# A change to a kernel

A Trainium2 kernel in Tile for eight cores. Each change is traced through the code before it is run; then its result is given, and at the end why.

## The inputs

From the reference program:

~~~python
kernel_name = 'mk_seq_postln_d2_jaxref_r8_389827'
~~~

The reference program's inputs, by name, type and shape, before any split over the cores:

~~~text
L0_attn_x: bfloat16 [8, 256, 128]
L0_attn_wave_w: bfloat16 [16, 128]
L0_attn_wave_b: bfloat16 [16]
L0_attn_kernel_w: bfloat16 [512, 128]
L0_attn_kernel_b: bfloat16 [512]
L0_attn_out_w: bfloat16 [128, 128]
L0_ffn_ln_g: bfloat16 [128]
L0_ffn_ln_b: bfloat16 [128]
L0_ffn_abel_w: bfloat16 [128, 128]
L0_ffn_abel_b: bfloat16 [128]
L0_ffn_gate_w_moe: bfloat16 [128, 8]
L0_ffn_gate_b_moe: bfloat16 [8]
L0_ffn_w1: bfloat16 [8, 128, 512]
L0_ffn_b1: bfloat16 [8, 512]
L0_ffn_w2: bfloat16 [8, 512, 128]
L0_ffn_b2: bfloat16 [8, 128]
L0_ffn_gens: bfloat16 [3, 128, 128]
L0_ffn_mix_w: bfloat16 [256, 1]
L0_ffn_mix_b: bfloat16 [1]
L1_attn_qkv_w: bfloat16 [384, 128]
L1_attn_qkv_b: bfloat16 [384]
L1_attn_proj_w: bfloat16 [128, 128]
L1_attn_proj_b: bfloat16 [128]
L1_ffn_Wg: bfloat16 [128, 8]
L1_ffn_W1: bfloat16 [8, 128, 256]
L1_ffn_W2: bfloat16 [8, 128, 256]
L1_ffn_W3: bfloat16 [8, 256, 128]
~~~

## The kernel

This version passes the check below. Parts that the changes do not touch are left out, as marked.

~~~python
import numpy as np
import ml_dtypes
import concourse.bass as bass
from concourse import mybir
F32 = mybir.dt.float32
F16 = mybir.dt.float16
BF = mybir.dt.bfloat16
I16 = mybir.dt.int16
U32 = mybir.dt.uint32
ALU = mybir.AluOpType
ACT = mybir.ActivationFunctionType
AX = mybir.AxisListType
EPS = 1e-5
SQ = 6
def input_shard_spec():
    return {"L0_attn_x": (("core_a", "core_b", "hbm"), None, None)}
def _tables():
    p = np.arange(128)
    rho = p % 8
    eye = np.eye(128, dtype=np.float32)
    cols = []
    cols.append(-np.stack([p, p + 128], 1).astype(np.float32))
    cols.append(rho[:, None].astype(np.float32))
    le = np.stack([(rho <= s) for s in range(7)], 1).astype(np.float32)
    eq = -np.stack([(rho == s) for s in range(8)], 1).astype(np.float32)
    cols += [le, eq]
    cols.append(np.tile(np.arange(8, dtype=np.float32), (128, 1)))
    cols.append(-np.stack([(p // 16 == h) for h in range(8)], 1).astype(np.float32))
    cols.append(np.full((128, 2), -0.5, np.float32))
    cols.append(np.full((128, 1), 32.0, np.float32))
    cols.append(-np.stack([(p % 32) // 8 == 1, (p % 32) // 8 == 2], 1).astype(np.float32))
    c32 = np.concatenate(cols, 1)
    J = np.zeros((96, 8, 8, 32), np.float32)
    Jc = np.zeros((96, 8, 32), np.float32)
    Jb = np.zeros((96, 8, 64), np.float32)
    sig = np.arange(8)[:, None]
    pp = np.arange(32)[None, :]
    for part in range(3):
        for h in range(8):
            J[part * 8 + h, :, h, :] = 8 * pp + sig
            J[24 + part * 8 + h, :, h, :] = 1.0
            Jc[part * 8 + h, h, :] = 8 * pp[0]
            Jc[48 + part * 8 + h, h, :] = 1.0
            Jb[part * 8 + h, h, :] = 8 * np.arange(64)
            Jb[72 + part * 8 + h, h, :] = 1.0
    l = np.arange(256)
    Q1 = (31 - (l[None, :] // 8) == np.arange(32)[:, None]).astype(np.float32)
    b = ml_dtypes.bfloat16
    J = J.reshape(96, 4, 2, 8, 32).transpose(0, 1, 3, 2, 4)
    JJ = np.concatenate([J.reshape(96, 2048), Jc.reshape(96, 256), Jb.reshape(96, 512)], 1)
    r = np.arange(32)[:, None]
    bb = np.arange(64)[None, :]
    M = np.where(((bb <= r) | (bb >= 33 + r)) & (bb >= 1), 0.0, np.where(bb < 32, -8192.0, 8192.0))
    Q1 = np.concatenate([Q1, np.tile(M[:, None, :], (1, 8, 1)).reshape(32, 512).astype(np.float32)], 1)
    early = np.concatenate([eye.astype(b), np.ascontiguousarray(c32.astype(np.float32)).view(b)], 1)
    return np.ascontiguousarray(early), JJ.astype(b), Q1.astype(b)
def kernel(tc, ins, outs):
    nc = tc.nc
# ... lines 59 to 62 left out
    q1d = nc.inline_tensor(q1n, name="tabq")
    with (
        tc.sbuf_pool(name="wt", bufs=1) as wp,
        tc.sbuf_pool(name="act", bufs=6) as ap_,
        tc.sbuf_pool(name="wk", bufs=3) as wk,
        tc.psum_pool(name="pa", bufs=4) as pA,
# ... lines 69 to 71 left out
    ):
        def A_(shape, dt, name):
            return pA.tile(shape, dt, name=name, tag="A")
        def B_(shape, dt, name):
            return pB.tile(shape, dt, name=name, tag="B")
        def R_(shape, dt, name):
            return pR.tile(shape, dt, name=name, tag="R")
        def C_(shape, dt, name):
            return pC.tile(shape, dt, name=name, tag="C")
        V, S, P, T = nc.vector, nc.scalar, nc.gpsimd, nc.tensor
        def W(shape, dt, name):
            return wp.tile(shape, dt, name=name)
        ones = W([128, 256], BF, "ones")
        V.memset(ones[:], 1.0)
        tl = W([1, 2], F32, "tl")
        S.activation(tl[:, 0:1], ones[0:1, 0:1], ACT.Gelu)
        early = W([128, en.shape[1]], BF, "early")
        nc.scalar.dma_start(out=early, in_=ed[:, :])
# ... lines 90 to 93 left out
        nc.scalar.dma_start(out=wvb[0:1, :], in_=ins["L0_attn_wave_b"][:].rearrange("(a c) -> a c", a=1))
        xb = W([128, 2, 128], BF, "xb")
        nc.sync.dma_start(out=xb[:], in_=ins["L0_attn_x"][0].rearrange("(t p) c -> p t c", p=128))
        kwn = W([128, 4, 128], BF, "kwn")
        nc.sync.dma_start(out=kwn[:], in_=ins["L0_attn_kernel_w"].rearrange("(r p) c -> p r c", p=128))
# ... lines 99 to 102 left out
        nc.sync.dma_start(out=kbn[:], in_=bass.AP(tensor=kb.tensor, offset=0, ap=[[1, 32], [64, 8], [1, 33]]))
        jt = W([96, 2816], BF, "jt")
        nc.sync.dma_start(out=jt[:, 2048:2816], in_=jd[:, 2048:2816])
        nc.sync.dma_start(out=jt[:, 0:2048], in_=jd[:, 0:2048])
        gns = W([128, 3, 128], BF, "gns")
        nc.sync.dma_start(out=gns[:], in_=ins["L0_ffn_gens"].rearrange("g a b -> a g b"))
# ... lines 109 to 123 left out
        c32 = early[:, 128:].bitcast(F32)
        eye16 = W([128, 128], F16, "eye16")
        S.copy(out=eye16[:], in_=eye)
        e32t = W([128, 128], F32, "e32t")
        S.copy(out=e32t[:], in_=eye)
        eye32 = e32t[:]
        o = 0
# ... lines 131 to 138 left out
        lom = c32[:, o + 37:o + 39]
        dle = W([128, 7, 128], F16, "dle")
        deq = W([128, 8, 128], F16, "deq")
        P.tensor_mul(dle[:], eye.unsqueeze(1).to_broadcast([128, 7, 128]), mle.unsqueeze(2).to_broadcast([128, 7, 128]))
        P.tensor_mul(deq[:], eye.unsqueeze(1).to_broadcast([128, 8, 128]), meq.unsqueeze(2).to_broadcast([128, 8, 128]))
        gate = W([128, 8], BF, "gate")
        nc.sync.dma_start(out=gate[:], in_=ins["L0_ffn_gate_w_moe"][:, :])
# ... lines 146 to 180 left out
        P.tensor_copy(out=gate32[:], in_=gate[:])
        wg32 = W([128, 8], F32, "wg32")
        P.tensor_copy(out=wg32[:], in_=wg[:])
        lng32 = W([128, 2], F32, "lng32")
        P.tensor_copy(out=lng32[:], in_=lng[:])
        mixb32 = W([128, 1], F32, "mixb32")
        P.tensor_scalar(out=mixb32[:], in0=mixb[:], scalar1=0.5, scalar2=1.0, op0=ALU.mult, op1=ALU.mult)
# ... lines 188 to 194 left out
        V.tensor_copy(out=xT[:], in_=pt[:])
# ... lines 196 to 202 left out
        V.tensor_copy(out=wvT[:], in_=pt[:])
# ... lines 204 to 208 left out
        def rot_steps():
# ... lines 210 to 216 left out
            gnT = wk.tile([128, 3, 128], BF, name="gnT", tag="gnT")
# ... lines 218 to 221 left out
            for k in range(6, 1, -1):
                gk = wk.tile([128, 3, 128], F16, name="gk", tag="gk")
# ... lines 224 to 229 left out
                if k > 2:
                    w16 = wk.tile([128, 3, 128], F16, name="ew", tag="ew")
                    S.copy(out=w16[:], in_=pe[:])
                    if k == 4:
                        yield
            ex = wk.tile([128, 3, 128], F32, name="ex", tag="ex")
            V.tensor_add(ex[:], pe[:], ga[:])
            yield
            for s in range(SQ + 1):
                e16 = wk.tile([128, 3, 128], F16, name="e16", tag="ew")
                S.copy(out=e16[:], in_=ex[:])
                pf = R_([128, 3, 128], F16, "pf")
                for g in range(3):
                    T.transpose(pf[:, g], e16[:, g], eye16[:])
                eT = wk.tile([128, 3, 128], F16, name="eT", tag="gk")
                S.copy(out=eT[:], in_=pf[:])
                if s == SQ:
                    break
                pe = R_([128, 3, 128], F32, "pe")
                for g in range(3):
                    T.matmul(pe[:, g], lhsT=eT[:, g], rhs=e16[:, g], start=True, stop=True)
                ex2 = wk.tile([128, 3, 128], F32, name="ex", tag="ex")
                V.scalar_tensor_tensor(out=ex2[:], in0=ex[:], scalar=2.0, in1=pe[:], op0=ALU.mult, op1=ALU.add)
                ex = ex2
                yield
            yield
            pe = R_([128, 128], F32, "pe")
            T.matmul(pe[:], lhsT=eT[:, 0], rhs=e16[:, 1], start=True, stop=True)
            f32_ = wk.tile([128, 128], F32, name="f32_", tag="df")
            P.tensor_add(f32_[:], ex[:, 0], ex[:, 1])
            f2 = wk.tile([128, 128], F32, name="f2", tag="xnp")
            V.tensor_add(f2[:], f32_[:], pe[:])
            f16_ = wk.tile([128, 128], F16, name="f16_", tag="ew")
            S.copy(out=f16_[:], in_=f2[:])
            pf = R_([128, 128], F16, "pf")
            T.transpose(pf[:], f16_[:], eye16[:])
            fT = wk.tile([128, 128], F16, name="fT", tag="gk")
            S.copy(out=fT[:], in_=pf[:])
            yield
            pe = R_([128, 128], F32, "pe")
            T.matmul(pe[:], lhsT=fT[:], rhs=e16[:, 2], start=True, stop=True)
            f3 = wk.tile([128, 128], F32, name="f3", tag="df")
# ... lines 272 to 274 left out
            yield
            pf = R_([128, 128], F32, "pf")
            T.transpose(pf[:], rot[:, 0:128], eye32)
            rotT = W([128, 128], F32, "rotT")
            S.copy(out=rotT[:], in_=pf[:])
            pe = R_([128, 1], F32, "pe")
            T.matmul(pe[:], lhsT=rotT[:], rhs=mwn32[:], start=True, stop=True)
            S.copy(out=rot[:, 128:129], in_=pe[:])
        th0 = W([128, 2, 8], F32, "th0")
        th1 = W([128, 2, 8], F32, "th1")
        S.activation(th0[:], pw[:, :, 0::2], ACT.Tanh, scale=0.5)
        S.activation(th1[:], pw[:, :, 1::2], ACT.Tanh)
        kwT = W([128, 8, 64], BF, "kwT")
        pt = B_([128, 4, 128], BF, "pt")
        for r in range(4):
            T.transpose(pt[:, r], kwn[:, r], eye)
        S.copy(out=kwT[:].rearrange("c h b -> c (h b)"), in_=pt[:].rearrange("c a b -> c (a b)"))
        kwd = W([128, 8, 64], F16, "kwd")
        V.memset(kwd[:, :, 0:1], 0.0)
# ... lines 294 to 298 left out
        xoE = W([16, 128], F16, "xoE")
        ka = W([128, 2, 8, 33], F16, "ka")
        dk = W([128, 2, 8, 32], F16, "dk")
        ndk = W([128, 2, 8, 32], F16, "ndk")
        def prep_pk(t):
            pk = (A_ if t == 0 else B_)([128, 8, 33], F32, "pk")
            for qi in range(16):
                q = 16 * t + qi
                T.matmul(pk[:], lhsT=xm[:, q], rhs=kwT[:, :, 31 - q:64 - q], start=(qi == 0), stop=False)
            T.matmul(pk[:], lhsT=q1[:, 128 * t:128 * t + 128], rhs=kbn[:], start=False, stop=True)
            S.copy(out=ka[:, t], in_=pk[:])
            V.tensor_copy(out=kab[:, t], in_=pk[:, :, 0::32])
            V.tensor_sub(dk[:, t], ka[:, t, :, 1:33], ka[:, t, :, 0:32])
        fr = W([128, 2, 8], F32, "fr")
        V.tensor_scalar(out=fr[:], in0=th0[:], scalar1=7.5, scalar2=8.5, op0=ALU.mult, op1=ALU.add)
        vv = W([128, 2, 4, 8], F32, "vv")
        V.reciprocal(out=vv[:, :, 0, :], in_=fr[:])
        t15 = W([128, 2, 8], F32, "t15")
        V.tensor_scalar(out=t15[:], in0=th1[:], scalar1=-1.0, scalar2=15.5, op0=ALU.mult, op1=ALU.add)
        for t in range(2):
            V.scalar_tensor_tensor(out=vv[:, t, 1, :], in0=vv[:, t, 0, :], scalar=nlc[:, t:t + 1], in1=t15[:, t, :], op0=ALU.mult, op1=ALU.add)
        V.scalar_tensor_tensor(out=vv[:, :, 2, :], in0=vv[:, :, 0, :], scalar=rho, in1=vv[:, :, 1, :], op0=ALU.mult, op1=ALU.add)
        t16 = W([128, 2, 8], F32, "t16")
        V.tensor_scalar(out=t16[:], in0=t15[:], scalar1=0.5 - 2.0 ** -18, scalar2=None, op0=ALU.add)
        V.scalar_tensor_tensor(out=vv[:, :, 3, :], in0=vv[:, :, 0, :], scalar=-256.0, in1=t16[:], op0=ALU.mult, op1=ALU.add)
        ss = W([128, 2, 4, 3, 8], BF, "ss")
        r1 = W([128, 2, 4, 8], F32, "r1")
        V.tensor_copy(out=ss[:, :, :, 0, :], in_=vv[:])
        V.tensor_sub(r1[:], vv[:], ss[:, :, :, 0, :])
        V.tensor_copy(out=ss[:, :, :, 1, :], in_=r1[:])
        V.tensor_sub(ss[:, :, :, 2, :], r1[:], ss[:, :, :, 1, :])
        xo = W([128, 2, 8, 128], F16, "xo")
        rs_it = rot_steps()
        def rstep(n=1):
            for _ in range(n):
                next(rs_it, None)
        def prep_xo():
            for k in range(2):
                for hh in range(2):
                    px = A_([128, 512], F32, "px")
                    T.matmul(px[:], lhsT=xTr[:, 4 * k:4 * k + 4, :].rearrange("c s p -> c (s p)"), rhs=owx[:, 4 * hh:4 * hh + 4, :], start=True, stop=True)
                    S.copy(out=xo[:, k, 4 * hh:4 * hh + 4].rearrange("p a b -> p (a b)"), in_=px[:])
            nc.sync.dma_start(out=xoE[0:8, :], in_=xo[0:1, 0])
            nc.sync.dma_start(out=xoE[8:16, :], in_=xo[127:128, 1])
        prep_pk(0)
        sT = W([96, 256], BF, "sT")
        pt = B_([96, 256], BF, "pt")
        for t in range(2):
            T.transpose(pt[:, 128 * t:128 * t + 128], ss[:, t].rearrange("p a b c -> p (a b c)"), eye)
        S.copy(out=sT[:], in_=pt[:])
        fb = W([128, 2, 8, 64], F16, "fb")
        P.tensor_copy(out=fb[:], in_=fr[:].unsqueeze(3).to_broadcast([128, 2, 8, 64]))
        pt = B_([128, 128], BF, "pt")
        T.transpose(pt[:], own[:], eye)
        owT = W([128, 128], BF, "owT")
        S.copy(out=owT[:], in_=pt[:])
        owx = W([128, 8, 128], BF, "owx")
        xTr = W([128, 8, 32], BF, "xTr")
        S.copy(out=xTr[:], in_=xT[:].rearrange("c (p s) -> c s p", s=8))
        P.tensor_mul(owx[:], owT[:].unsqueeze(1).to_broadcast([128, 8, 128]), mhd.unsqueeze(2).to_broadcast([128, 8, 128]))
        rstep()
        kbf = W([32, 8, 64], F16, "kbf")
        P.memset(kbf[:, :, 0:1], 0.0)
        P.tensor_sub(kbf[:, :, 1:64], kbb[:, :, 0:63], kbb[:, :, 1:64])
        u2 = W([128, 2, 2, 8], F32, "u2")
        V.tensor_copy(out=u2[:, :, 0, :], in_=vv[:, :, 1, :])
        V.scalar_tensor_tensor(out=u2[:, :, 1, :], in0=vv[:, :, 0, :], scalar=255.0, in1=vv[:, :, 1, :], op0=ALU.mult, op1=ALU.add)
        n2 = W([128, 2, 2, 8], I16, "n2")
        S.activation(n2[:], u2[:], ACT.Relu)
        n2f = W([128, 2, 2, 8], F32, "n2f")
        V.tensor_scalar(out=n2f[:], in0=n2[:], scalar1=31.0, scalar2=None, op0=ALU.min)
        e2 = W([128, 2, 2, 8], F32, "e2")
        V.tensor_sub(e2[:], n2f[:], u2[:])
        cnt = W([128, 2, 2, 8], F32, "cnt")
        V.scalar_tensor_tensor(out=cnt[:, :, 0, :], in0=e2[:, :, 0, :], scalar=0.0, in1=n2f[:, :, 0, :], op0=ALU.is_lt, op1=ALU.add)
        V.scalar_tensor_tensor(out=cnt[:, :, 1, :], in0=e2[:, :, 1, :], scalar=0.0, in1=n2f[:, :, 1, :], op0=ALU.is_le, op1=ALU.add)
        V.tensor_scalar(out=cnt[:, :, 1, :], in0=cnt[:, :, 1, :], scalar1=-1.0, scalar2=32.0, op0=ALU.mult, op1=ALU.add)
        keep = W([128, 2, 2, 8], F32, "keep")
        V.tensor_scalar(out=keep[:, :, 0, :], in0=e2[:, :, 0, :], scalar1=0.0, scalar2=None, op0=ALU.is_ge)
        V.tensor_scalar(out=keep[:, :, 1, :], in0=e2[:, :, 1, :], scalar1=0.0, scalar2=None, op0=ALU.is_le)
        def prep_nd(t):
            pu = B_([128, 256], F32, "puc")
            T.matmul(pu[:], lhsT=sT[:, 128 * t:128 * t + 128], rhs=jt[:, 2048:2304], start=True, stop=True)
            ncx = wk.tile([128, 256], I16, name="ncx", tag="nt")
            S.activation(ncx[:], pu[:], ACT.Relu)
            ec = wk.tile([128, 256], F16, name="ec", tag="ee")
            V.scalar_tensor_tensor(out=ec[:], in0=ncx[:], scalar=31.0, in1=pu[:], op0=ALU.min, op1=ALU.subtract)
            V.scalar_tensor_tensor(out=ndk[:, t].rearrange("p a b -> p (a b)"), in0=ec[:], scalar=0.0,
                                   in1=dk[:, t].rearrange("p a b -> p (a b)"), op0=ALU.is_lt, op1=ALU.mult)
        def prep_edge(t):
            ts_ = slice(128 * t, 128 * t + 128)
            cn = A_([128, 512], F32, "cn")
            T.matmul(cn[:], lhsT=sT[:, ts_], rhs=jt[:, 2304:2816], start=True, stop=False)
            T.matmul(cn[:], lhsT=q1[:, ts_], rhs=q1[:, 256:768], start=False, stop=True)
            ci = wk.tile([128, 512], I16, name="ci", tag="nt")
            civ = ci[:].rearrange("p (h e b) -> p h e b", h=8, e=2)
            cnv = cn[:].rearrange("p (h e b) -> p h e b", h=8, e=2)
            S.activation(civ[:, :, 0, :], cnv[:, :, 0, :], ACT.Relu)
            S.activation(civ[:, :, 1, :], cnv[:, :, 1, :], ACT.Relu, scale=-1.0, bias=c32t)
            kd = A_([128, 8, 64], F32, "kd")
            T.matmul(kd[:], lhsT=q1[:, ts_], rhs=kbf[:], start=True, stop=False)
            T.matmul(kd[:], lhsT=xT[:, ts_], rhs=kwd[:], start=False, stop=True)
            pr = wk.tile([128, 512], F32, name="pr", tag="pr")
            V.scalar_tensor_tensor(out=pr[:], in0=ci[:], scalar=32.0, in1=kd[:].rearrange("p a b -> p (a b)"), op0=ALU.min, op1=ALU.mult)
            V.tensor_reduce(out=red[:, t], in_=pr[:].rearrange("p (h e b) -> p h e b", h=8, e=2), axis=AX.X, op=ALU.add)
            tm = wk.tile([128, 2, 8], F32, name="tm", tag="tm")
            V.tensor_mul(tm[:, 0], cnt[:, t, 0], kab[:, t, :, 0])
            V.tensor_mul(tm[:, 1], cnt[:, t, 1], kab[:, t, :, 1])
            V.scalar_tensor_tensor(out=edge[:, t, 0], in0=tm[:, 0], scalar=-1.0, in1=red[:, t, :, 0], op0=ALU.mult, op1=ALU.subtract)
            V.tensor_sub(edge[:, t, 1], red[:, t, :, 1], tm[:, 1])
            pt = B_([16, 128], F16, "pt")
            T.transpose(pt[:], edge[:, t].rearrange("p a b -> p (a b)"), eye16[:])
            V.tensor_copy(out=edT[:, ts_], in_=pt[:])
        def stage_edge(t, zp):
            T.matmul(zp, lhsT=edT[:, 128 * t:128 * t + 128], rhs=xoE[:], start=False, stop=True, skip_group_check=True)
        def ln_stats(xr, both):
            st = wk.tile([128, 6], F32, name="st", tag="st")
            mv = wk.tile([128, 2], F32, name="mv", tag="mv")
            V.bn_stats(out=st[:], in_=xr)
            V.bn_aggr(out=mv[:], in_=st[:])
            n = 2 if both else 1
            pv = wk.tile([128, 2], F32, name="pv", tag="pv")
            V.tensor_scalar(out=pv[:, 0:1], in0=mv[:, 1:2], scalar1=EPS, scalar2=None, op0=ALU.add)
            if both:
                V.tensor_scalar(out=pv[:, 1:2], in0=mv[:, 1:2], scalar1=1.0 + EPS, scalar2=EPS * EPS, op0=ALU.mult, op1=ALU.add)
            rs = wk.tile([128, 2], F32, name="rs", tag="rs")
            P.tensor_tensor(out=rs[:, 0:n], in0=pv[:, 0:n], in1=mhalf[:, 0:n], op=ALU.pow)
            return mv, rs
        x1 = W([128, 2, 128], F32, "x1")
        xn16 = W([128, 256], F16, "xn16")
        xn32 = W([128, 256], F32, "xn32")
        def stage_u(t, k):
            ts_ = slice(128 * t, 128 * t + 128)
            uu = []
            for bb in range(2):
                b = 2 * k + bb
                u_ = A_([128, 512], F32, "uu")
                T.matmul(u_[:], lhsT=sT[:, ts_], rhs=jt[:, 512 * b:512 * b + 512], start=True, stop=True)
                uu.append(u_)
            return uu
        def stage_mat(t, k, uu=None):
            ts_ = slice(128 * t, 128 * t + 128)
            am = wk.tile([128, 8, 4, 32], F16, name="am", tag="am")
            if uu is None:
                uu = stage_u(t, k)
            ww = [A_([128, 512], F32, "ww") for _ in range(2)]
            for s4 in range(4):
                s = 4 * k + s4
                wv = ww[s4 // 2][:].rearrange("p (h s q) -> p h s q", h=8, s=2)[:, :, s4 % 2, :]
                T.matmul(wv, lhsT=eye16[:], rhs=ka[:, t, :, 0:32], start=True, stop=False)
                T.matmul(wv, lhsT=(dle[:, s] if s < 7 else eye16[:]), rhs=dk[:, t], start=False, stop=False)
                T.matmul(wv, lhsT=deq[:, s], rhs=ndk[:, t], start=False, stop=True)
            nt = wk.tile([128, 1024], I16, name="nt", tag="nt")
            w16 = wk.tile([128, 1024], F16, name="w16", tag="w16")
            ee = wk.tile([128, 1024], F16, name="ee", tag="ee")
            for bb in range(2):
                sb = slice(512 * bb, 512 * bb + 512)
                S.activation(nt[:, sb], uu[bb][:], ACT.Relu)
                V.scalar_tensor_tensor(out=ee[:, sb], in0=nt[:, sb], scalar=31.0, in1=uu[bb][:], op0=ALU.min, op1=ALU.subtract)
            for bb in range(2):
                S.copy(out=w16[:, 512 * bb:512 * bb + 512], in_=ww[bb][:])
            ea = ee
            V.tensor_scalar(out=ea[:].bitcast(I16), in0=ee[:].bitcast(I16), scalar1=0x7fff, scalar2=None, op0=ALU.bitwise_and)
            dd = wk.tile([128, 2, 512], F16, name="dd", tag="dd")
            V.tensor_mul(dd[:], ea[:].rearrange("p (b x) -> p b x", b=2), fb[:, t].rearrange("p a b -> p (a b)").unsqueeze(1).to_broadcast([128, 2, 512]))
            gg = dd[:].rearrange("p b x -> p (b x)")
            V.tensor_scalar(out=gg, in0=dd[:].rearrange("p b x -> p (b x)"), scalar1=1.0, scalar2=1.0, op0=ALU.min, op1=ALU.subtract)
            V.tensor_mul(am[:].rearrange("p h (b s) q -> p b h (s q)", b=2), gg.rearrange("p (b h x) -> p b h x", b=2, h=8),
                         w16[:].rearrange("p (b h x) -> p b h x", b=2, h=8))
            return am
        def stage_z(t, k, am, zp):
            ec_ = am[:, :, 0, 0] if k == 0 else am[:, :, 3, 31]
            V.tensor_mul(ec_, ec_, keep[:, t, k])
            aps = B_([128, 8, 128], F16, "aps")
            for h in range(8):
                T.transpose(aps[:, h], am[:, h].rearrange("p s q -> p (s q)"), eye16[:])
            aT = wk.tile([128, 8, 128], F16, name="aT", tag="aT")
            S.copy(out=aT[:].rearrange("p a b -> p (a b)"), in_=aps[:].rearrange("p a b -> p (a b)"))
            for h in range(8):
                T.matmul(zp, lhsT=aT[:, h], rhs=xo[:, k, h], start=(k == 0 and h == 0), stop=False, skip_group_check=True)
        def stage_ln(t, zp):
            X_ = R_ if t == 0 else B_
            ts_ = slice(128 * t, 128 * t + 128)
            xr = wk.tile([128, 128], F32, name="xr", tag="xr")
            V.tensor_add(xr[:], zp, xb[:, t])
            mv, rs = ln_stats(xr[:], True)
            xnp = wk.tile([128, 128], F32, name="xnp", tag="xnp")
            V.tensor_scalar(out=xnp[:], in0=xr[:], scalar1=mv[:, 0:1], scalar2=rs[:, 1:2], op0=ALU.subtract, op1=ALU.mult)
            pt = X_([128, 128], F32, "pt")
            T.transpose(pt[:], xnp[:], eye32)
            V.tensor_scalar(out=xn32[:, ts_], in0=pt[:], scalar1=lng32[:, 0:1], scalar2=lng32[:, 1:2], op0=ALU.mult, op1=ALU.add)
            S.activation(xn16[:, ts_], pt[:], ACT.Identity, scale=lng32[:, 0:1], bias=lng32[:, 1:2])
            V.tensor_scalar(out=x1[:, t], in0=xr[:], scalar1=mv[:, 0:1], scalar2=rs[:, 0:1], op0=ALU.subtract, op1=ALU.mult)
        wds = [W([128, 8], F32, "wd%d" % t) for t in range(2)]
        def gating(t, xT32, g32, gb, X_=None):
            pl = (X_ or B_)([128, 8], F32, "pl")
            lg = wk.tile([128, 8], F32, name="lg", tag="lg")
            T.matmul(pl[:], lhsT=xT32[:, 128 * t:128 * t + 128], rhs=g32[:], start=True, stop=True)
            if gb is not None:
                V.tensor_add(lg[:], pl[:], gb[:])
            else:
                V.tensor_copy(out=lg[:], in_=pl[:])
            m8 = wk.tile([128, 8], F32, name="m8", tag="m8")
            i8 = wk.tile([128, 8], U32, name="i8", tag="i8")
            V.max_with_indices(m8[:], i8[:], lg[:])
            i8f = wk.tile([128, 2], F32, name="i8f", tag="i8f")
            d = wk.tile([128, 1], F32, name="d", tag="d")
            V.tensor_sub(d[:], m8[:, 0:1], m8[:, 1:2])
            th = wk.tile([128, 1], F32, name="th", tag="th")
            S.activation(th[:], d[:], ACT.Tanh, scale=0.5)
            V.tensor_copy(out=i8f[:], in_=i8[:, 0:2])
            w12 = wk.tile([128, 2], F32, name="w12", tag="w12")
            V.tensor_scalar(out=w12[:, 0:1], in0=th[:], scalar1=0.5, scalar2=0.5, op0=ALU.mult, op1=ALU.add)
            V.tensor_scalar(out=w12[:, 1:2], in0=th[:], scalar1=-0.5, scalar2=0.5, op0=ALU.mult, op1=ALU.add)
            oh = wk.tile([128, 2, 8], F32, name="oh", tag="oh")
            for j in range(2):
                V.tensor_scalar(out=oh[:, j], in0=io8, scalar1=i8f[:, j:j + 1], scalar2=w12[:, j:j + 1], op0=ALU.is_equal, op1=ALU.mult)
            V.tensor_add(wds[t][:], oh[:, 0], oh[:, 1])
        w1v = w1s[:].rearrange("c e (p k) -> c e k p", k=4)
        b1v = b1s.rearrange("c e (p k) -> c e k p", k=4)
        def up0(t, e2):
            ts_ = slice(128 * t, 128 * t + 128)
            hs = ap_.tile([128, 2, 4, 128], F16, name="hs", tag="hs")
            for ee_ in range(2):
                ph = A_([128, 512], F32, "ph")
                e = 2 * e2 + ee_
                for k in range(4):
                    pv_ = ph[:, 128 * k:128 * k + 128]
                    T.matmul(pv_, lhsT=w1v[:, e, k, :], rhs=xn16[:, ts_], start=True, stop=False)
                    T.matmul(pv_, lhsT=b1v[:, e, k, :], rhs=ones[:, 0:128], start=False, stop=True)
                S.activation(hs[:, ee_].rearrange("p k q -> p (k q)"), ph[:], ACT.Gelu)
            return hs
        def accum(t, e, ps, init, macc):
            if e == 0 and init is None:
                V.tensor_scalar(out=macc, in0=ps, scalar1=wds[t][:, 0:1], scalar2=None, op0=ALU.mult)
            else:
                V.scalar_tensor_tensor(out=macc, in0=ps, scalar=wds[t][:, e:e + 1], in1=(init if e == 0 else macc), op0=ALU.mult, op1=ALU.add)
        macc = W([128, 2, 128], F32, "macc")
        def down0(t, e2, hs):
            pp = A_([128, 2, 128], F32, "dn")
            for ee_ in range(2):
                e = 2 * e2 + ee_
                ps = pp[:, ee_]
                for k in range(4):
                    T.matmul(ps, lhsT=hs[:, ee_, k], rhs=w2s[:, e, k], start=(k == 0), stop=False, skip_group_check=True)
                T.matmul(ps, lhsT=ones[:, 0:128], rhs=b2s[:, e], start=False, stop=True, skip_group_check=True)
            for ee_ in range(2):
                accum(t, 2 * e2 + ee_, pp[:, ee_], None, macc[:, t])
        ab = W([128, 2, 128], F32, "ab")
        xa = W([128, 2, 128], F32, "xa")
        sab = W([128, 2], F32, "sab")
        def abel(t):
            pa = B_([128, 128], F32, "pab")
            T.matmul(pa[:], lhsT=xn16[:, 128 * t:128 * t + 128], rhs=abw[:], start=True, stop=False)
            T.matmul(pa[:], lhsT=ones[:, 0:128], rhs=abb, start=False, stop=True)
            S.activation(ab[:, t], pa[:], ACT.Gelu)
            jk = wk.tile([128, 128], F32, name="jk", tag="jk")
            V.scalar_tensor_tensor(out=jk[:], in0=ab[:, t], scalar=1.0, in1=mwa[:], op0=ALU.mult, op1=ALU.mult, accum_out=sab[:, t:t + 1])
            V.scalar_tensor_tensor(out=xa[:, t], in0=x1[:, t], scalar=2.0, in1=ab[:, t], op0=ALU.mult, op1=ALU.add)
        x2 = W([128, 2, 128], F32, "x2")
        x2T = W([128, 2, 256], F16, "x2T")
        def mix(t):
            ts_ = slice(128 * t, 128 * t + 128)
            pt = B_([128, 128], F32, "pt")
            T.transpose(pt[:], macc[:, t], eye32)
            mT = wk.tile([128, 128], F32, name="mT", tag="oT")
            S.copy(out=mT[:], in_=pt[:])
            pn = B_([128, 129], F32, "pn")
            T.matmul(pn[:], lhsT=mT[:], rhs=rot[:], start=True, stop=True)
            sm = wk.tile([128, 1], F32, name="sm", tag="sm")
            V.tensor_add(sm[:], pn[:, 128:129], sab[:, t:t + 1])
            th = wk.tile([128, 1], F32, name="th", tag="th")
# ... lines 571 to 573 left out
            df = wk.tile([128, 128], F32, name="df", tag="df")
            V.tensor_sub(df[:], pn[:, 0:128], ab[:, t])
            g = wk.tile([128, 1], F32, name="g", tag="d")
            V.tensor_scalar(out=g[:], in0=th[:], scalar1=0.5, scalar2=0.5, op0=ALU.mult, op1=ALU.add)
            xr = wk.tile([128, 128], F32, name="xr", tag="xr")
            V.scalar_tensor_tensor(out=xr[:], in0=df[:], scalar=g[:], in1=xa[:, t], op0=ALU.mult, op1=ALU.add)
            mv, rs = ln_stats(xr[:], False)
            V.tensor_scalar(out=x2[:, t], in0=xr[:], scalar1=mv[:, 0:1], scalar2=rs[:, 0:1], op0=ALU.subtract, op1=ALU.mult)
            pt = B_([128, 128], F32, "pt")
            T.transpose(pt[:], x2[:, t], eye32)
            S.copy(out=x2T[:, 0, ts_], in_=pt[:])
            V.tensor_sub(x2T[:, 1, ts_], pt[:], x2T[:, 0, ts_])
        acc = C_([128, 2, 128], F32, "acc")
        uu00 = stage_u(0, 0)
        prep_nd(0)
        m00 = stage_mat(0, 0, uu00)
        prep_pk(1)
        rstep()
        zp0 = acc[:, 0]
        prep_xo()
        prep_nd(1)
        rstep()
        m01 = stage_mat(0, 1)
        stage_z(0, 0, m00, zp0)
        rstep()
        m10 = stage_mat(1, 0)
        prep_edge(0)
        stage_z(0, 1, m01, zp0)
        stage_edge(0, zp0)
        rstep()
        zp1 = acc[:, 1]
        m11 = stage_mat(1, 1)
        prep_edge(1)
        stage_ln(0, zp0)
        stage_z(1, 0, m10, zp1)
        rstep()
        gating(0, xn32, gate32, gateb, R_)
        stage_z(1, 1, m11, zp1)
        stage_edge(1, zp1)
        rstep()
        for c4 in range(4):
            P.memset(bz[:, 1408 * c4:1408 * c4 + 1408], 0.0)
        nc.sync.dma_start(out=b1s[0:1], in_=ins["L0_ffn_b1"][:, :].rearrange("(a e) f -> a e f", a=1))
        nc.sync.dma_start(out=abb[0:1, :], in_=ins["L0_ffn_abel_b"][:].rearrange("(a c) -> a c", a=1))
        nc.sync.dma_start(out=b2s[0:1], in_=ins["L0_ffn_b2"][:, :].rearrange("(a e) f -> a e f", a=1))
        nc.sync.dma_start(out=qvb[0:1, :], in_=ins["L1_attn_qkv_b"][256:384].rearrange("(a c) -> a c", a=1))
        nc.sync.dma_start(out=prb[0:1, :], in_=ins["L1_attn_proj_b"][:].rearrange("(a c) -> a c", a=1))
        qs = W([128, 4, 256], F16, "qs")
        qm = W([128, 4, 256], F16, "qm")
        ks = W([128, 4, 256], F16, "ks")
        va = W([128, 2, 16, 17], F16, "va")
        P.memset(va[:], 1.0)
        mx = W([128, 2, 4, 4, 32], F16, "mx")
        P.memset(mx[:], 0.0)
        x3 = W([128, 2, 128], F32, "x3")
        x3T16 = W([128, 256], F16, "x3T16")
        x3T32 = W([128, 256], F32, "x3T32")
        def qkv(t):
            ts_ = slice(128 * t, 128 * t + 128)
            hi = wk.tile([128, 1024], F16, name="hi", tag="g2")
            for r in (1, 0):
                pq = A_([128, 512], F32, "pq")
                for g in range(4):
                    o_ = pq[:, 128 * g:128 * g + 128]
                    for hl in range(2):
                        T.matmul(o_, lhsT=qkT[:, r, g], rhs=x2T[:, hl, ts_], start=(hl == 0), stop=False)
                    T.matmul(o_, lhsT=qkb[:, r, g], rhs=ones[:, 0:128], start=False, stop=True)
                S.copy(out=hi[:, 512 * r:512 * r + 512], in_=pq[:])
                V.scalar_tensor_tensor(out=(qs if r == 0 else ks)[:, :, ts_], in0=hi[:, 512 * r:512 * r + 512].rearrange("p (g q) -> p g q", g=4), scalar=lom[:, r:r + 1],
                                       in1=pq[:].rearrange("p (g q) -> p g q", g=4), op0=ALU.mult, op1=ALU.add)
            pv_ = B_([128, 128], F32, "pv")
            for hl in range(2):
                T.matmul(pv_[:], lhsT=x2T[:, hl, ts_], rhs=vwT[:], start=(hl == 0), stop=False)
            T.matmul(pv_[:], lhsT=ones[:, 0:128], rhs=qvb, start=False, stop=True)
            S.copy(out=va[:, t, :, 0:8], in_=pv_[:].rearrange("p (h d) -> p h d", h=16))
            V.tensor_sub(va[:, t, :, 8:16], pv_[:].rearrange("p (h d) -> p h d", h=16), va[:, t, :, 0:8])
        mxp = W([128, 2, 2, 4, 4], F16, "mxp")
        def rowmax_part(t, kt):
            ts_ = slice(128 * t, 128 * t + 128)
            for i in range(4):
                sl = slice(32 * i, 32 * i + 32)
                psc = B_([128, 4, 128], F32, "psc")
                for g in range(4):
                    T.matmul(psc[:, g], lhsT=qs[sl, g, ts_], rhs=ks[sl, g, 128 * kt:128 * kt + 128], start=True, stop=True)
                V.tensor_reduce(out=mxp[:, t, kt, :, i:i + 1], in_=psc[:], axis=AX.X, op=ALU.max, negate=True)
        def rowmax(t):
            ts_ = slice(128 * t, 128 * t + 128)
            V.tensor_tensor(out=mx[:, t, :, :, 24:25].rearrange("p g i o -> p g (i o)"), in0=mxp[:, t, 0], in1=mxp[:, t, 1], op=ALU.min)
            pm = B_([128, 4, 128], F16, "pm")
            for g in range(4):
                T.transpose(pm[:, g], mx[:, t, g].rearrange("p a b -> p (a b)"), eye16[:])
            V.tensor_add(qm[:, :, ts_], pm[:], qs[:, :, ts_])
        def att(t):
            ts_ = slice(128 * t, 128 * t + 128)
            po = R_([128, 16, 17], F32, "po")
            for i in range(4):
                sl = slice(32 * i, 32 * i + 32)
                pe_ = wk.tile([128, 4, 2, 128], F16, name="pex", tag="g2")
                for g2 in range(2):
# ... lines 673 to 682 left out
            if t == 1:
                S.activation(tl[:, 0:1], pe_[0:1, 3, 1, 0:1], ACT.Silu)
            return po
        def proj(t, po):
            ts_ = slice(128 * t, 128 * t + 128)
            rc = wk.tile([128, 16, 1], F32, name="rc", tag="rc")
            V.reciprocal(out=rc[:], in_=po[:, :, 16:17])
            ol = wk.tile([128, 16, 8], F32, name="ol", tag="jk")
            V.tensor_copy(out=ol[:], in_=po[:, :, 8:16])
            V.tensor_add(ol[:], ol[:], po[:, :, 0:8])
            oo = wk.tile([128, 16, 8], F32, name="oo", tag="oo")
            V.tensor_mul(oo[:], ol[:], rc[:].to_broadcast([128, 16, 8]))
            pt = B_([128, 128], F32, "pt")
            T.transpose(pt[:], oo[:].rearrange("p h d -> p (h d)"), eye32)
            oT = wk.tile([128, 128], F32, name="oT", tag="oT")
            V.tensor_copy(out=oT[:], in_=pt[:])
            pp = B_([128, 128], F32, "pp")
            T.matmul(pp[:], lhsT=oT[:], rhs=prT[:], start=True, stop=False)
            T.matmul(pp[:], lhsT=ones[:, 0:128], rhs=prb, start=False, stop=True)
            xr = wk.tile([128, 128], F32, name="xr", tag="xr")
            V.tensor_add(xr[:], pp[:], x2[:, t])
            mv, rs = ln_stats(xr[:], False)
            V.tensor_scalar(out=x3[:, t], in0=xr[:], scalar1=mv[:, 0:1], scalar2=rs[:, 0:1], op0=ALU.subtract, op1=ALU.mult)
            pt = B_([128, 128], F32, "pt")
            T.transpose(pt[:], x3[:, t], eye32)
            V.tensor_copy(out=x3T32[:, ts_], in_=pt[:])
            S.copy(out=x3T16[:, ts_], in_=pt[:])
        m1v = m1s[:].rearrange("c e (p k) -> c e k p", k=2)
        m2v = m2s[:].rearrange("c e (p k) -> c e k p", k=2)
        def up1(t, e2):
            ts_ = slice(128 * t, 128 * t + 128)
            ph = A_([128, 512], F32, "ph1")
            pg = A_([128, 512], F32, "pg1")
# ... lines 716 to 721 left out
            sl_ = wk.tile([128, 512], F16, name="sl", tag="ee")
            S.activation(sl_[:], ph[:], ACT.Silu)
            sg = ap_.tile([128, 2, 2, 128], F16, name="sg", tag="hs")
            V.tensor_mul(sg[:].rearrange("p e k q -> p (e k q)"), pg[:], sl_[:])
            return sg
        def down1(t, e2, sg):
            pp = (C_ if e2 % 2 == 0 else R_)([128, 2, 128], F32, "dn")
            for ee_ in range(2):
                e = 2 * e2 + ee_
                ps = pp[:, ee_]
                for k in range(2):
                    T.matmul(ps, lhsT=sg[:, ee_, k], rhs=m3s[:, e, k], start=(k == 0), stop=(k == 1), skip_group_check=True)
            for ee_ in range(2):
                accum(t, 2 * e2 + ee_, pp[:, ee_], x3[:, t], macc[:, t])
        mine = W([128, 2, 128], BF, "mine")
        def fin(t):
            mv, rs = ln_stats(macc[:, t], False)
            V.tensor_scalar(out=mine[:, t], in0=macc[:, t], scalar1=mv[:, 0:1], scalar2=rs[:, 0:1], op0=ALU.subtract, op1=ALU.mult)
        h00 = up0(0, 0)
# ... lines 741 to 769 left out
        V.tensor_copy(out=vwT[:], in_=pt[:, 2])
        V.tensor_copy(out=prT[:], in_=pt[:, 3])
# ... lines 772 to 830 left out
~~~

## The check

Each version is built for the chip and then run in the instruction-level simulator with its race detector on. The run must end, and the outputs must be finite and agree with the reference within bounds. A version can fail by a data race, a semaphore race, a deadlock, NaN or inf, wrong values, a read of memory that it has not written, or a refusal by the build. The simulator fills memory that was never written with NaN and refuses most reads of bytes that still belong to an earlier tile. Tile gives a tile its slot at its first write; tiles of one tag take their slots in the order in which the code first writes them, while other ready work may be reordered; a deadlock over slots is found when the kernel is built.

## Change 1, to the kernel above

~~~diff
--- before.py
+++ after.py
@@ -11,6 +11,7 @@
 ACT = mybir.ActivationFunctionType
 AX = mybir.AxisListType
 EPS = 1e-5
+IF_ENG = (mybir.EngineType.PE, mybir.EngineType.Activation, mybir.EngineType.DVE)
 SQ = 6
 def input_shard_spec():
     return {"L0_attn_x": (("core_a", "core_b", "hbm"), None, None)}
@@ -360,6 +361,15 @@
         kbf = W([32, 8, 64], F16, "kbf")
         P.memset(kbf[:, :, 0:1], 0.0)
         P.tensor_sub(kbf[:, :, 1:64], kbb[:, :, 0:63], kbb[:, :, 1:64])
+        fl = W([128, 17], BF, "fl")
+        V.tensor_scalar(out=fl[:, 0:16], in0=fr[:].rearrange("p t h -> p (t h)"), scalar1=2.0, scalar2=None, op0=ALU.is_lt)
+        V.tensor_reduce(out=fl[:, 16:17], in_=fl[:, 0:16], axis=AX.X, op=ALU.max)
+        pf = B_([1, 1], F32, "pfl")
+        T.matmul(pf[:], lhsT=fl[:, 16:17], rhs=ones[:, 0:1], start=True, stop=True)
+        fli = W([1, 1], mybir.dt.int32, "fli")
+        V.tensor_copy(out=fli[:], in_=pf[:])
+        xres = W([128, 2, 128], F32, "xres")
+        P.tensor_copy(out=xres[:], in_=xb[:])
         u2 = W([128, 2, 2, 8], F32, "u2")
         V.tensor_copy(out=u2[:, :, 0, :], in_=vv[:, :, 1, :])
         V.scalar_tensor_tensor(out=u2[:, :, 1, :], in0=vv[:, :, 0, :], scalar=255.0, in1=vv[:, :, 1, :], op0=ALU.mult, op1=ALU.add)
@@ -436,18 +446,21 @@
                 T.matmul(u_[:], lhsT=sT[:, ts_], rhs=jt[:, 512 * b:512 * b + 512], start=True, stop=True)
                 uu.append(u_)
             return uu
-        def stage_mat(t, k, uu=None):
-            ts_ = slice(128 * t, 128 * t + 128)
-            am = wk.tile([128, 8, 4, 32], F16, name="am", tag="am")
-            if uu is None:
-                uu = stage_u(t, k)
+        def stage_w(t, k, nd):
             ww = [A_([128, 512], F32, "ww") for _ in range(2)]
             for s4 in range(4):
                 s = 4 * k + s4
                 wv = ww[s4 // 2][:].rearrange("p (h s q) -> p h s q", h=8, s=2)[:, :, s4 % 2, :]
                 T.matmul(wv, lhsT=eye16[:], rhs=ka[:, t, :, 0:32], start=True, stop=False)
                 T.matmul(wv, lhsT=(dle[:, s] if s < 7 else eye16[:]), rhs=dk[:, t], start=False, stop=False)
-                T.matmul(wv, lhsT=deq[:, s], rhs=ndk[:, t], start=False, stop=True)
+                T.matmul(wv, lhsT=deq[:, s], rhs=nd, start=False, stop=True)
+            return ww
+        def stage_mat(t, k, uu=None):
+            ts_ = slice(128 * t, 128 * t + 128)
+            am = wk.tile([128, 8, 4, 32], F16, name="am", tag="am")
+            if uu is None:
+                uu = stage_u(t, k)
+            ww = stage_w(t, k, ndk[:, t])
             nt = wk.tile([128, 1024], I16, name="nt", tag="nt")
             w16 = wk.tile([128, 1024], F16, name="w16", tag="w16")
             ee = wk.tile([128, 1024], F16, name="ee", tag="ee")
@@ -476,11 +489,53 @@
             S.copy(out=aT[:].rearrange("p a b -> p (a b)"), in_=aps[:].rearrange("p a b -> p (a b)"))
             for h in range(8):
                 T.matmul(zp, lhsT=aT[:, h], rhs=xo[:, k, h], start=(k == 0 and h == 0), stop=False, skip_group_check=True)
+        def close_taps():
+            rv = nc.values_load(fli[0:1, 0:1], min_val=0, max_val=128, engines=IF_ENG)
+            with tc.If(rv > 0):
+                z2 = R_([128, 2, 128], F32, "z2")
+                for t in range(2):
+                    ts_ = slice(128 * t, 128 * t + 128)
+                    nd2 = wk.tile([128, 8, 32], F16, name="nd2", tag="aT")
+                    V.tensor_sub(nd2[:], dk[:, t], ndk[:, t])
+                    for k in range(2):
+                        uu = stage_u(t, k)
+                        ww = stage_w(t, k, nd2[:])
+                        am = wk.tile([128, 8, 4, 32], F16, name="am2", tag="am")
+                        nt = wk.tile([128, 1024], I16, name="nt", tag="nt")
+                        w16 = wk.tile([128, 1024], F16, name="w16", tag="w16")
+                        ee = wk.tile([128, 1024], F16, name="ee", tag="ee")
+                        dd = wk.tile([128, 1024], F16, name="dd", tag="dd")
+                        fbt = fb[:, t].rearrange("p a b -> p (a b)")
+                        for bb in range(2):
+                            sb = slice(512 * bb, 512 * bb + 512)
+                            S.activation(nt[:, sb], uu[bb][:], ACT.Relu)
+                            S.copy(out=w16[:, sb], in_=ww[bb][:])
+                            V.scalar_tensor_tensor(out=ee[:, sb], in0=nt[:, sb], scalar=31.0, in1=uu[bb][:], op0=ALU.min, op1=ALU.subtract)
+                            V.tensor_scalar(out=ee[:, sb].bitcast(I16), in0=ee[:, sb].bitcast(I16), scalar1=0x7fff, scalar2=None, op0=ALU.bitwise_and)
+                            V.scalar_tensor_tensor(out=dd[:, sb], in0=ee[:, sb], scalar=1.0, in1=fbt, op0=ALU.subtract, op1=ALU.mult)
+                            V.tensor_scalar(out=dd[:, sb], in0=dd[:, sb], scalar1=1.0, scalar2=0.0, op0=ALU.add, op1=ALU.max)
+                            V.scalar_tensor_tensor(out=dd[:, sb], in0=uu[bb][:], scalar=0.0, in1=dd[:, sb], op0=ALU.is_ge, op1=ALU.mult)
+                            V.scalar_tensor_tensor(out=dd[:, sb], in0=uu[bb][:], scalar=31.0, in1=dd[:, sb], op0=ALU.is_le, op1=ALU.mult)
+                            V.scalar_tensor_tensor(out=am[:, :, 2 * bb:2 * bb + 2, :].rearrange("p h s q -> p h (s q)"),
+                                                   in0=dd[:, sb].rearrange("p (h x) -> p h x", h=8), scalar=-1.0,
+                                                   in1=w16[:, sb].rearrange("p (h x) -> p h x", h=8), op0=ALU.mult, op1=ALU.mult)
+                        ec_ = am[:, :, 0, 0] if k == 0 else am[:, :, 3, 31]
+                        kp = wk.tile([128, 8], F32, name="kp", tag="lg")
+                        V.tensor_scalar(out=kp[:], in0=keep[:, t, k], scalar1=-1.0, scalar2=1.0, op0=ALU.mult, op1=ALU.add)
+                        V.tensor_mul(ec_, ec_, kp[:])
+                        aps = B_([128, 8, 128], F16, "aps")
+                        for h in range(8):
+                            T.transpose(aps[:, h], am[:, h].rearrange("p s q -> p (s q)"), eye16[:])
+                        aT = wk.tile([128, 8, 128], F16, name="aT", tag="aT")
+                        S.copy(out=aT[:].rearrange("p a b -> p (a b)"), in_=aps[:].rearrange("p a b -> p (a b)"))
+                        for h in range(8):
+                            T.matmul(z2[:, t], lhsT=aT[:, h], rhs=xo[:, k, h], start=(k == 0 and h == 0), stop=(k == 1 and h == 7))
+                    V.tensor_add(xres[:, t], xres[:, t], z2[:, t])
         def stage_ln(t, zp):
             X_ = R_ if t == 0 else B_
             ts_ = slice(128 * t, 128 * t + 128)
             xr = wk.tile([128, 128], F32, name="xr", tag="xr")
-            V.tensor_add(xr[:], zp, xb[:, t])
+            V.tensor_add(xr[:], zp, xres[:, t])
             mv, rs = ln_stats(xr[:], True)
             xnp = wk.tile([128, 128], F32, name="xnp", tag="xnp")
             V.tensor_scalar(out=xnp[:], in0=xr[:], scalar1=mv[:, 0:1], scalar2=rs[:, 1:2], op0=ALU.subtract, op1=ALU.mult)
@@ -604,6 +659,7 @@
         zp1 = acc[:, 1]
         m11 = stage_mat(1, 1)
         prep_edge(1)
+        close_taps()
         stage_ln(0, zp0)
         stage_z(1, 0, m10, zp1)
         rstep()
~~~

### Trace

**Step 1. Hunks in order.**
- `IF_ENG`: a constant naming three engines.
- After `kbf`: new SBUF `fl` [128,17] BF, `fli` [1,1] int32, `xres` [128,2,128] F32; one tag "B" PSUM tile [1,1].
- `stage_mat`: its weight matmuls move into `stage_w(t, k, nd)`, two tag "A" tiles per call.
- `close_taps`: a register load and a `tc.If`; inside it, `z2` from tag "R", four "A" and one "B" tile per (t, k), and wk tags aT, am, nt, w16, ee, dd, lg.
- `stage_ln`: its residual is `xres` instead of `xb`.
- The call sits between `prep_edge(1)` and `stage_ln(0, zp0)`.

**Step 2. The flag.** `fr` is written in full by `V.tensor_scalar(out=fr[:], in0=th0[:] ...)`. The compare fills `fl[:, 0:16]` with 0 or 1, and the reduce fills column 16. Is a bf16 reduce a low-precision fault? The op is max over 0 and 1, so nothing is summed. The same form, a max reduce into a 2-byte tile, appears at `mxp`, declared F16. The matmul contracts [128,1] with `ones[:, 0:1]`, which was memset to 1, so the count is an integer from 0 to 128 in fp32. That agrees with `max_val=128`. VectorE evacuates PSUM to int32 in SBUF, with one PSUM input, which is legal. GpSimd touches only `xb` and `xres`, both SBUF. All bytes are written before their reads.

**Step 3. The refactor.** `stage_mat` used to take `uu` before `ww`, and it still does: `uu = stage_u(t, k)` and then `stage_w`. The operand `nd` is `ndk[:, t]`, as before. The order of first writes in tag A is unchanged. This closes at once.

**Step 4. Tag am, three slots.** Before the call, m00, m01, m10 and m11 are allocated in that order. m00 ends at `stage_z(0, 0, ...)` and m01 at `stage_z(0, 1, ...)`. m10 and m11 are read only after the call, so two slots stay held. Does the branch, which writes four `am2` tiles, starve? One slot is free, m01's. Trip (0,0) takes it, and its last reader is the eighth transpose into `aps`. Trip (0,1) can then take the same slot, and likewise (1,0) and (1,1). Strict rotation would instead point the second trip at m10's slot, whose reader follows the If, and that would be a cycle. However, slots come from a pool of free slots at first write, so the released one serves. No branch tile waits on work placed after the If.

**Step 5. Other slots in the branch.** Tag A has `bufs=4`. Each trip takes two `uu` and two `ww`, exactly four, all read inside the same trip. Earlier A tiles end with `prep_edge(1)`, where `pr` and `ci` consume `cn` and `kd`.

Tag aT has three slots. `nd2` holds one for both values of k, and each `aT` takes one more, so at most three are live. `nd2` is 512 B against aT's 2048 B, so the slot size does not grow. `kp` is [128,8] F32, the same as `lg`. `dd` is 1024 F16, the same size as before. The nt, ee and w16 tiles of m11 are consumed in its own stage.

Tag R: is a rotation tile held across the If? Five `rstep` calls precede it. In the printed loop each `pe` is read by `ex2` before the yield, and each `pf` is read by the `eT` copy before the next `pe`. The first part of `rot_steps` and the buffer count of pR are left out. On the printed lines no R tile stays open at a yield in the squaring loop, so `z2` can get a bank even if there is only one.

**Step 6. Accumulation in z2.** It takes 1024 B of one bank. For t=0, start is set at k=0, h=0 and stop at k=1, h=7; then t=1 starts. The Trainium skill's PSUM page says that a starting matmul clears the written bits of the whole bank but not the data. Does t=1's start spoil t=0? Group 0 takes no further matmul by then, so its 16-matmul sum survives, and the DVE add reads it. That read against PE writes to the same bank is ordered by Tile's bank tracking. `acc` is in pool C, a separate bank: zp0 is finished by then and zp1 is not affected.

**Step 7. Is the added value right if the branch is taken?** `fr` lies in 1 to 16. The main path takes the nearest tap, with weight max(0, 1−|e|·fr). A second tap at distance 1−|e| ≤ 1 matters only when fr < 2, which is the flag's test.

New dd: (|e|−1)·fr, plus 1, max 0. That equals 1−(1−|e|)·fr clipped at zero. Example: fr=1.5, |e|=0.4 gives 0.1, while the main path gives 0.4.

The masks u ≥ 0 and u ≤ 31 drop positions with no second tap. Outside them dd is finite, a few hundred at most, and times 0 gives 0, so no NaN follows.

The sign: the main path multiplies by min(...)−1, a negative weight, and here `scalar=-1.0` does the same. Both go through the same `xo`.

The value: `ndk` is dk where e<0 and zero elsewhere, so `dk − ndk` flips the choice of neighbour at rho == s. This selects the other tap.

**Step 8. Edges and layout.** `keep` admits the nearest tap at the end columns when its e lies inside the sequence; the second tap lies on the opposite side, so 1−keep is right. At e=0 the second weight is 1−fr ≤ 0, clipped. `cnt` already counts all outside taps, so nothing is counted twice.

In `dd[:, sb]` the columns are (h, s2, q), the order J is transposed to. `am[:, :, 2*bb:2*bb+2, :]` has 8×64 elements, matching. `fbt` is [128,512], h-major, matching. The two bb trips fill s 0..1 and 2..3, so all of `am` is written before the transposes.

**Step 9. Operand rules.** `uu` in PSUM pairs with `dd` or `nt` in SBUF, so no instruction has two PSUM inputs. The final add reads SBUF plus PSUM. All matmul operands in the branch are F16 pairs, or the BF pair `sT`/`jt`. The bitwise op on an I16 view repeats the main path's form on a slice.

**Step 10. Control flow.** The branch body uses only PE, Activation and DVE, exactly `IF_ENG`; no DMA or GpSimd work sits inside. The register load follows the DVE write of `fli`, which Tile orders. If the branch is skipped, `xres` holds the GpSimd copy of `xb`, complete for both t, and `stage_ln` adds the same values as before. If it is taken, both halves are updated before `stage_ln(0)`. `stage_ln(1)` lies in omitted lines, after this call in the text.

**Step 11. Space.** Growth is 1024 B for `xres` plus two small padded tiles. The total cannot be formed, since many allocations are left out, and the growth is small.

**Step 12. Weighing.** No fault follows. The riskiest access is the second `am2` write while m10 and m11 are held; the transposes into `aps` release the one free slot within the same trip, and allocation is from free slots. What remains uncertain is how the builder accounts for slots across the If. The forecast is that the version passes.

Verdict before the run: it passes the check (chance of passing: 77 in 100).

### Result

The version deadlocked.

~~~text
concourse.bass_interp.DeadlockException: Deadlock detected!
Tile am2_754 (needed by I-732, BassTileConditionalBlock from kernel.py::494) is waiting for a slot of tag 'am' of pool 'wk' (bufs=3); only 2 of that tag's slots are held (by am_579, am_667), but this control-flow block can't start until as many are free as its body uses.
If the tiles on a line above must be live at the same time, raise bufs= for their tag or give some of them another tag.
Core 0, ins I-993, InstTensorTensor from kernel.py::538 deadlocked waiting for instruction I-862, InstTensorTensor from kernel.py::533 to complete in instruction I-993
Core 0, ins I-996, InstBNStats from kernel.py::427 deadlocked waiting for instruction I-993, InstTensorTensor from kernel.py::538 to complete in instruction I-996
Core 0, ins I-997, InstBNStatsAggregate from kernel.py::428 deadlocked waiting for instruction I-996, InstBNStats from kernel.py::427 to complete in instruction I-997
Core 0, ins I-999, InstTensorScalarPtr from kernel.py::431 deadlocked waiting for instruction I-997, InstBNStatsAggregate from kernel.py::428 to complete in instruction I-999
Core 0, ins I-1000, InstTensorScalarPtr from kernel.py::433 deadlocked waiting for instruction I-997, InstBNStatsAggregate from kernel.py::428 to complete in instruction I-1000
Core 0, ins I-1002, InstTensorTensor from kernel.py::435 deadlocked waiting for instruction I-1000, InstTensorScalarPtr from kernel.py::433 to complete in instruction I-1002
Core 0, ins I-1002, InstTensorTensor from kernel.py::435 deadlocked waiting for instruction I-999, InstTensorScalarPtr from kernel.py::431 to complete in instruction I-1002
Core 0, ins I-1004, InstTensorScalarPtr from kernel.py::541 deadlocked waiting for instruction I-993, InstTensorTensor from kernel.py::538 to complete in instruction I-1004
Core 0, ins I-1004, InstTensorScalarPtr from kernel.py::541 deadlocked waiting for instruction I-1002, InstTensorTensor from kernel.py::435 to complete in instruction I-1004
[cut]
~~~

## Trying a fix

The message names tag `am` of `wk`: three slots, two held by am_579 and am_667, and the block needing `am2_754` cannot start until its body's whole use is free. `m00` and `m01` end at `stage_z(0, ...)`; the two holders are `m10` and `m11`, read only by `stage_z(1, ...)`, after `close_taps()`. One slot remains. The body writes four `am2` tiles and so uses more than one; reuse inside the body does not lower the claim made at its start. The `am2` line with `tag="am"` set this off. A repair can supply slots that no tile holds across the If. Tag `g2` has three, its printed tiles `hi` and `pex` are 2048 B like `am2`, and both come later. On the printed lines, no other tag of the body is held across.

~~~diff
--- before.py
+++ after.py
@@ -501,5 +501,5 @@
                         uu = stage_u(t, k)
                         ww = stage_w(t, k, nd2[:])
-                        am = wk.tile([128, 8, 4, 32], F16, name="am2", tag="am")
+                        am = wk.tile([128, 8, 4, 32], F16, name="am2", tag="g2")
                         nt = wk.tile([128, 1024], I16, name="nt", tag="nt")
                         w16 = wk.tile([128, 1024], F16, name="w16", tag="w16")
~~~

The body no longer claims `am`, so `m10` and `m11` may stay held while it runs. Tag `g2` offers three slots that no printed earlier tile holds, and its tile size does not grow, so no SBUF is added. The remaining risk is another tag that the first message hid: the body may claim all four A slots or an R slot, and the start of the rotation and the count of pR are left out. A pass is likely. Chance of passing: 80 in 100.

The patched version passed the check.

The run confirms that moving `am2` out of tag `am` removes the deadlock and uncovers no second fault in the check; the patched version was not run on a chip. The patch cures the fault and adds no barrier. It gives up no part of the change; `am2` now shares three slots with `hi` and `pex`. The run does not give the body's slot count, nor show that the left-out lines make no earlier `g2` tile. The sentence that reuse inside the body does not lower the claim goes too far if it is read as one free slot per tile: the patched body writes four `am2` tiles with three `g2` slots and sixteen tag "A" tiles with four slots, and it builds. No printed value of `fli` shows whether the branch was taken, so the pass alone does not confirm the values that the body computes.

## Why change 1 failed

Tile schedules a `tc.If` block as one unit, and the message adds the deciding rule: the block starts only when its body's slots are free. Before the change nothing in these lines was such a unit, so a tile took its slot alone, at its first write.

The held tiles also could not be released ahead of the block: `stage_z` first writes `aps` in tag B and `aT` in tag aT, and the block writes both tags earlier in the code.

On a chip. The build stops while the instructions are being ordered, so no program exists and nothing reaches a chip.

The trace in hindsight. Step 4 went wrong. It counted one free slot, then said "Trip (0,1) can then take the same slot" and "slots come from a pool of free slots at first write", as if the If were scheduled instruction by instruction. Its line "No branch tile waits on work placed after the If" is false.

The printed code showed `bufs=3`, two live `am` tiles read after the call, and four `am2` first writes in a `tc.If`. An If is a single scheduling unit, so slots for its body have to be free at its start, and one free slot was in doubt. Step 4 even named the cycle under strict rotation and dropped it.

Step 5 also counts live tiles per trip without the block's start rule. The patched version leaves those tags as they were and passes, so they hid no second fault. Step 12 repeated the reuse of the one free slot and wrongly concluded "No fault follows"; it named the uncertainty about slots across the If, yet left the forecast at a pass.

To carry over. When a `tc.If` body allocates from a tag, count the slots that its body uses against those free at its start; tiles live across the If count as held, and check whether their releasing code queues behind the block on another tag.
